# A change to a kernel

A Trainium2 kernel in raw Bass. Each change is traced through the code before it is run; then its result is given, and at the end why.

## The inputs

From the reference program:

~~~python
kernel_name = 'mk_seq_preln_d2_jaxref_r8_31c526'
~~~

The reference program's inputs, by name, type and shape:

~~~text
L0_attn_x: float32 [2, 1024, 128]
L0_attn_Wq: float32 [128, 128]
L0_attn_bq: float32 [128]
L0_attn_Wk: float32 [128, 128]
L0_attn_bk: float32 [128]
L0_attn_Wv: float32 [128, 128]
L0_attn_bv: float32 [128]
L0_attn_Wo: float32 [128, 128]
L0_attn_bo: float32 [128]
L0_ffn_w_gate: float32 [352, 128]
L0_ffn_w_up: float32 [352, 128]
L0_ffn_w_down: float32 [128, 352]
L1_attn_log_A: float32 [128, 32]
L1_attn_B_w: float32 [32, 128]
L1_attn_B_b: float32 [32]
L1_attn_C_w: float32 [32, 128]
L1_attn_C_b: float32 [32]
L1_attn_D_skip: float32 [128]
L1_attn_dt_w: float32 [128, 128]
L1_attn_dt_b: float32 [128]
L1_ffn_gate_w: float32 [128, 8]
L1_ffn_w1: float32 [8, 128, 512]
L1_ffn_b1: float32 [8, 512]
L1_ffn_w2: float32 [8, 512, 128]
L1_ffn_b2: float32 [8, 128]
~~~

## The kernel

This version passes the check below. Parts that the changes do not touch are left out, as marked.

~~~python
from contextlib import ExitStack
import numpy as np
import concourse.bass as bass
from concourse import mybir
F32 = mybir.dt.float32
BF16 = mybir.dt.bfloat16
F32R = mybir.dt.float32r
I32 = mybir.dt.int32
ALU = mybir.AluOpType
ACT = mybir.ActivationFunctionType
AX = mybir.AxisListType
P = 128
BATCH = 2
SEQ = 1024
TOKENS = BATCH * SEQ
D = 128
TILES = TOKENS // P
BANK = 512
CHUNKS = TOKENS // BANK
EPS = 1e-5
HEADS = 16
HD = D // HEADS
QUAD = 4
PASSES = BATCH * HEADS // QUAD
# ... lines 25 to 28 left out
ROWS = 96
ATT_SCALE = 1.0 / float(np.sqrt(np.float32(HD)))
# ... lines 31 to 36 left out
BELOW = float(np.nextafter(np.float32(1.0), np.float32(0.0)))
# ... lines 38 to 40 left out
PAIRS = TILES // 2
FFN = 352
PEEL = 12
RING = 4
QB = 16
NSTATE = 32
ROUNDS = NSTATE // RING
TURNED_FROM = 3
EXPERTS = 8
# ... lines 50 to 56 stand in the diff
def build_kernel(nc, i, out):
    ctx = ExitStack()
    def sb(name, shape, dt=F32):
        return ctx.enter_context(nc.sbuf_tensor(name, shape, dt))
    def sem(name):
        return ctx.enter_context(nc.semaphore(name))
    with ctx:
        ps = ctx.enter_context(nc.psum_tensor("ps", [P, 8, BANK], F32))
        x = sb("x", [P, TILES, D])
        xc = sb("xc", [P, TILES, D])
        sq = sb("sq", [P, TILES, D])
        xt = sb("xt", [P, TOKENS])
        ident = sb("ident", [P, P])
        stat = sb("stat", [P, 4, TILES])
# ... lines 71 to 76 stand in the diff
        wd_t = sb("wd_t", [P, 3, D])
        wdt = sb("wdt", [P, D])
        wbc = sb("wbc", [P, 2, D])
# ... lines 80 to 83 left out
        wgate = sb("wgate", [P, EXPERTS])
        b1r = sb("b1r", [EXPERTS * HT, P])
        b2 = sb("b2", [EXPERTS, D])
        tri = sb("tri", [P, EXPERTS, EXPERTS])
        ssm_t = sb("ssm_t", [P, 3, D])
        b1t = sb("b1t", [P, EXPERTS * (HT + 1)])
        first = sb("first", [P, EXPERTS])
        phase = ExitStack()
        def sb(name, shape, dt=F32):
            return phase.enter_context(nc.sbuf_tensor(name, shape, dt))
        w4 = sb("w4", [P, 4, D])
        perm = sb("perm", [P, 2, P])
        cos = sb("cos", [P, SEQ])
        sin = sb("sin", [P, SEQ])
        rot = sb("rot", [P, 2, 3, BANK])
# ... lines 99 to 104 stand in the diff
        prob = sb("prob", [P, 8, BANK])
        vq = [sb(f"vq{n}", [P, KT, QUAD, VW]) for n in range(SETS)]
        v = sb("v", [P, PASSES, KT, QC])
# ... lines 108 to 119 left out
        den = sb("den", [P, BATCH, HEADS * SEQ // P])
        rden = sq[:].rearrange("p (b t) c -> p b (t c)", b=BATCH)
# ... lines 122 to 132 left out
        cbr = sb("cbr", [P, RING, SEQ])
        abar = sb("abar", [P, RING, SEQ])
        hst = sb("hst", [P, RING, SEQ])
        hc = sb("hc", [P, RING, SEQ])
        dtx = sb("dtx", [P, TOKENS])
        ln_u = sb("ln_u", [P, SEQ])
        a_neg = sb("a_neg", [P, NSTATE])
        dt = sb("dt", [P, TOKENS])
        zt = sb("zt", [P, TOKENS])
# ... lines 142 to 144 left out
        dtxt = sb("dtxt", [P, BATCH, KT, D])
        bt = sb("bt", [P, BATCH, KT, NSTATE])
# ... lines 147 to 154 left out
        w12_h2, w12_l2 = (sb(w, [P, 2, HIDDEN], F32R) for w in ("w12_h2", "w12_l2"))
        over("over_hc", 2 * RING * SEQ - 2 * TOKENS - 4 * HIDDEN)
        comb_t = sb("comb_t", [EXPERTS, TOKENS])
        over("over_ln_u_a_neg", SEQ + NSTATE)
        gate = sb("gate", [P, 2, TOKENS])
# ... lines 160 to 163 left out
        over("over_bt", BATCH * KT * NSTATE)
        w12_h, w12_l = ([sb(f"{w}{n}", [P, 2, HIDDEN], F32R) for n in range(2)] + [late] for w, late in (("w12_h", w12_h2), ("w12_l", w12_l2)))
        lg = sb("lg", [P, TILES, EXPERTS])
        key = sb("key", [P, 2, TILES, EXPERTS])
        is01 = sb("is01", [P, 2, TILES, EXPERTS])
        top = sb("top", [P, 8, TILES])
        comb = sb("comb", [P, TILES, EXPERTS])
# ... lines 171 to 174 left out
        c_dram = nc.dram_tensor("c_dram", (EXPERTS, TOKENS), F32, kind="Internal").ap()
# ... lines 176 to 201 left out
        s_fill = sem("s_fill")
# ... lines 203 to 229 left out
        s_quant = sem("s_quant")
# ... lines 231 to 242 left out
        s_dtw = sem("s_dtw")
        s_zps = sem("s_zps")
# ... lines 245 to 250 stand in the diff
        s_bp2 = sem("s_bp2")
        s_bp3 = sem("s_bp3")
        s_rest3 = sem("s_rest3")
        s_bc = sem("s_bc")
# ... lines 255 to 262 left out
        s_c_out = [sem(f"s_c_out{n}") for n in range(BATCH)]
        s_c = [sem(f"s_c{n}") for n in range(RING)]
        s_dbx = sem("s_dbx")
        s_scan = sem("s_scan")
        s_hc = sem("s_hc")
        s_y3 = sem("s_y3")
        s_selb = sem("s_selb")
        s_lgps = sem("s_lgps")
        s_diff = sem("s_diff")
        s_ediff = sem("s_ediff")
        s_comb = sem("s_comb")
        s_combt_ps = sem("s_combt_ps")
        s_combt = sem("s_combt")
# ... lines 276 to 278 left out
        s_moe = sem("s_moe")
# ... lines 280 to 282 left out
        s_w_h = sem("s_w_h")
        s_w_l = sem("s_w_l")
# ... lines 285 to 288 left out
        s_gate = [sem(f"s_gate{n}") for n in range(2)]
# ... lines 290 to 292 left out
        count = {"dve": 0, "pool": 0}
        def dve_step(ins):
            count["dve"] += 1
            ins.then_inc(s_v1, 1)
            nc.vector.wait_ge(s_v1, count["dve"])
        def pool_step(ins):
            count["pool"] += 1
            ins.then_inc(s_p1, 1)
            nc.gpsimd.wait_ge(s_p1, count["pool"])
        def bc(ap2, n):
            return ap2.unsqueeze(2).to_broadcast([ap2.shape[0], ap2.shape[1], n])
        PIECES = ((0, 0), (0, 1), (1, 1), (1, 0), (2, 0), (2, 1), (3, 0), (3, 1))
        def part(u, n):
# ... lines 306 to 311 stand in the diff
            return m >= TURNED_FROM and (m % 3 != 0 if 12 <= m < NSTATE else m % 4 != 2)
        def unit_of(m):
# ... lines 314 to 319 stand in the diff
        BT_BANK, BACK_BANK = (6, 4), (4, 5, 0, 1)
        Z_BANK, B_BANK, C_BANK = (3, 3, 4, 6), (2, 2, 7, 4), (1, 0, 5, 7)
        def norm_dve_a(k, h, between=None):
            a, b = h * TILES // 2, (h + 1) * TILES // 2
            dve_step(nc.vector.tensor_reduce(stat[:, 0, a:b], x[:, a:b, :], AX.X, ALU.add))
# ... lines 325 to 328 left out
            nc.vector.scalar_tensor_tensor(xc[:, a:b, :], bc(stat[:, 0, a:b], D), -1.0 / D, x[:, a:b, :],
                                           ALU.mult, ALU.add).then_inc(s_centred, 1)
        def norm_dve_var(k, h):
            a, b = h * TILES // 2, (h + 1) * TILES // 2
            nc.vector.wait_ge(s_squared, 2 * k + h + 1 - 2 * (k >= 2))
            nc.vector.tensor_reduce(stat[:, 2, a:b], sq[:, a:b, :], AX.X, ALU.add).then_inc(s_var, 1)
        def norm_dve_scale(k, h):
            a, b = h * TILES // 2, (h + 1) * TILES // 2
# ... lines 337 to 341 left out
        def norm_dve_mean(k, h):
            a, b = h * TILES // 2, (h + 1) * TILES // 2
            dve_step(nc.vector.tensor_reduce(stat[:, 0, a:b], x[:, a:b, :], AX.X, ALU.add))
            nc.vector.tensor_scalar(stat[:, 1, a:b], stat[:, 0, a:b], -1.0 / D, None, ALU.mult).then_inc(s_centred, 1)
        def norm_act(k, h):
            a, b = h * TILES // 2, (h + 1) * TILES // 2
# ... lines 348 to 354 left out
        def spread_act(k, h):
            a, b = h * TILES // 2, (h + 1) * TILES // 2
# ... lines 357 to 364 left out
        def scale_act(k, h):
            a, b = h * TILES // 2, (h + 1) * TILES // 2
# ... lines 367 to 373 left out
        def norm_pool(k, h):
            a, b = h * TILES // 2, (h + 1) * TILES // 2
# ... lines 376 to 379 left out
            pool_step(nc.gpsimd.tensor_scalar(stat[:, 3, a:b], stat[:, 2, a:b], 1.0 / D, EPS, ALU.mult, ALU.add))
            ins = nc.gpsimd.tensor_tensor(stat[:, 3, a:b], stat[:, 3, a:b], expo[:, a:b], ALU.pow)
            if (k, h) in ((1, 1), (2, 0)):
                pool_step(ins)
                ins = nc.gpsimd.tensor_tensor(stat[:, 0, a:b], stat[:, 1, a:b], stat[:, 3, a:b], ALU.mult)
# ... lines 385 to 402 left out
        HID_PIECE = (2, 4, 5, 6)
# ... lines 404 to 407 left out
        def quant(n, src, dst, ready, free=None, scaled=None, rounded=None, before_last=None):
# ... lines 409 to 412 left out
            if n >= 2:
                nc.vector.wait_ge(s_quant, n - 1)
# ... lines 415 to 430 left out
            nc.vector.tensor_tensor(blocks(dst), blocks(q), bc(blk[:, 1], QB), ALU.mult).then_inc(s_quant, 1)
# ... lines 432 to 438 left out
        def _(sp):
# ... lines 440 to 450 left out
            for b, t in (("bv", bv_all), ("bo", bo_all)):
                sp.dma_start(t[:], i["L0_attn_" + b].rearrange("(o c) -> o c", o=1).to_broadcast([P, D])).then_inc(s_const, 16)
            def fill_set(n):
                for k, t in enumerate((qs[n], ks[n])):
                    sp.dma_start(t[PROD:ROWS].rearrange("n f (a h) t -> n (f a) (h t)", h=2), fill[:, k]).then_inc(s_set[n], 16)
# ... lines 456 to 482 left out
            def store_parts(u, groups):
# ... lines 484 to 486 left out
                for g in groups:
                    sp.dma_start(dst[4 * (c // 2) + g, c % 2].rearrange("n c t -> c n t"),
                                 part_rows(u, slice(QC * g, QC * g + QC))).then_inc(s_parts_out[u], 16)
            def load_heads(it, p, f):
                for h in range(QUAD):
                    q, k = (t[bass.ds(it, 1), f].rearrange("o n (d h) t -> (o n d) h t", h=QUAD)[0:2 * HD, h]
                            for t in (q_dram, k_dram))
                    sp.dma_start(km[p][32 * h:32 * h + 32, f], k.unsqueeze(0).to_broadcast([2, 2 * HD, BANK])).then_inc(s_qm[p], 16)
                    for a in range(2):
                        sp.dma_start(qm[p][32 * h + 16 * a:32 * h + 16 * a + 16, f],
                                     q[HD * a:HD * a + HD].unsqueeze(0).to_broadcast([2, HD, BANK])).then_inc(s_qm[p], 16)
            def load_q(it, p, f, done):
                sp.dma_start(qs[p][0:PROD, f], q_dram[bass.ds(it, 1), f].rearrange(
                    "o n (d h) t -> (o n d) (h t)", h=QUAD).unsqueeze(1).to_broadcast([PARTS * HD, PARTS, QUAD * BANK])).then_inc(done, 16)
# ... lines 501 to 518 left out
            sp.wait_ge(s_fill, 1)
# ... lines 520 to 570 left out
            def load_denominators(b):
# ... lines 572 to 575 left out
                sp.dma_start(rden[STORED[b], b], r_dram[b, 0:heads].unsqueeze(1).to_broadcast([heads, HD, SEQ])).then_inc(s_num, 16)
# ... lines 577 to 593 left out
            def load_expert(e, p):
                sp.dma_start(w12[p][:, 0], i["L1_ffn_w1"][bass.ds(e, 1)].rearrange("o c h -> c (o h)")).then_inc(s_w12[p], 16)
                sp.dma_start(w12[p][:, 1].rearrange("p (t c) -> p t c", c=D),
                             i["L1_ffn_w2"][bass.ds(e, 1)].rearrange("o (t p) c -> p (o t) c", p=P)).then_inc(s_w12[p], 16)
            def load_gate(e, p):
                sp.dma_start(gate[:, p], c_dram[bass.ds(e, 1)].to_broadcast([P, TOKENS])).then_inc(s_gate[p], 16)
# ... lines 600 to 639 stand in the diff
                    next_expert(e + 2)
            ov = out.rearrange("b (t p) c -> p (b t) c", p=P)
            for c in range(CHUNKS):
# ... lines 643 to 646 left out
        def _(pool):
            nc.gpsimd.memset(zero[:], 0.0)
            nc.gpsimd.memset(none_b[:], 0.0)
# ... lines 650 to 655 stand in the diff
            pool.wait_ge(s_rstd, 2)
            for n in range(SETS):
                ins = nc.gpsimd.memset(vq[n][:], 1.0)
            pool_step(ins)
            def third_part(u):
# ... lines 661 to 663 left out
                nc.gpsimd.tensor_tensor(part(u, 2), rest[:, b], part(u, 1), ALU.subtract).then_inc(s_part3, 1)
            for u in range(2 * CHUNKS):
# ... lines 666 to 669 left out
                nc.gpsimd.tensor_tensor(rest[:, b], rot[:, b, 2], part(u, 0), ALU.subtract).then_inc(s_rest, 1)
# ... lines 671 to 691 left out
            def outflow(m):
                pool.wait_ge(s_scan, m + 1)
                pool.wait_ge(s_c[m % RING], 16 * (m // RING + 1))
                if m >= RING:
                    pool.wait_ge(s_y3, m - RING + 1)
                nc.gpsimd.tensor_tensor(hc[:, m % RING], hst[:, m % RING], cbr[:, m % RING], ALU.mult).then_inc(s_hc, 1)
            def upper_weights(e):
# ... lines 699 to 702 left out
                nc.gpsimd.tensor_tensor(w12_h[e % 3][:], w12[p], zero[:].unsqueeze(2).to_broadcast([P, 2, HIDDEN]),
                                        ALU.subtract).then_inc(s_w_h, 1)
            def lower_weights(e):
                p = e % 2
                pool.wait_ge(s_w_h, e + 1)
                nc.gpsimd.tensor_tensor(w12_l[e % 3][:], w12[p], w12_h[e % 3][:].bitcast(F32), ALU.subtract).then_inc(s_w_l, 1)
            pool.wait_ge(s_normed, 6)
            for m in range(BATCH * NSTATE - 1):
# ... lines 711 to 713 left out
                if m == 22:
                    lower_weights(0)
                if m == 41:
# ... lines 717 to 726 stand in the diff
        @block.scalar
        def _(act):
# ... lines 729 to 750 left out
            def one_pass(it, first, earlier, between={}):
                for s in range(STEPS):
                    if s in between:
                        between[s]()
                    for j in range(4):
# ... lines 756 to 759 left out
                        nc.scalar.activation(prob[:, n % 8], ps[:, 4 + (first + n) % 3], ACT.Exp,
# ... lines 761 to 796 left out
            def evacuated(p):
                g, m = divmod(p, 2)
                w = slice(m * 2 * FFN, (m + 1) * 2 * FFN)
# ... lines 800 to 824 left out
            def z_projected(c):
                w = slice(c * BANK, (c + 1) * BANK)
                act.wait_ge(s_zps, 3 * c + 1)
                nc.scalar.activation(zt[:, w], ps[:, Z_BANK[c]], ACT.Identity, bias=cols[:, 0:1]).then_inc(s_z, 1)
# ... lines 829 to 831 left out
            def softplus_exp(b):
                w = slice(b * SEQ, (b + 1) * SEQ)
                act.wait_ge(s_z, 2 * (b + 1))
                nc.scalar.activation(dt[:, w], zt[:, w], ACT.Abs).then_inc(s_e, 1)
                act.wait_ge(s_e, 2 * b + 1)
                nc.scalar.activation(dt[:, w], dt[:, w], ACT.Exp, scale=-1.0).then_inc(s_e, 1)
            def first_parts(b):
                w = slice(b * SEQ, (b + 1) * SEQ)
# ... lines 840 to 850 stand in the diff
                nc.scalar.activation(bcp[64:P, w], bc32[64:P, 0, w], ACT.Copy).then_inc(s_bp2, 1)
            def factors(m):
                b, n = divmod(m, NSTATE)
                if m >= RING:
                    act.wait_ge(s_scan, m - RING + 1)
                nc.scalar.activation(abar[:, m % RING], dt[:, b * SEQ:(b + 1) * SEQ], ACT.Exp,
# ... lines 857 to 865 left out
            def skipped(b):
                w = slice(b * SEQ, (b + 1) * SEQ)
                act.wait_ge(s_dt, 2 * b + 1)
                nc.scalar.activation(zt[:, w], xt[:, w], ACT.Copy, scale=cols[:, 3:4]).then_inc(s_skip, 1)
# ... lines 870 to 881 left out
            nc.scalar.activation(b1t[:], ps[:, 0, 3 * D:3 * D + EXPERTS * (HT + 1)], ACT.Copy).then_inc(s_dtw, 1)
# ... lines 883 to 892 left out
            nc.scalar.activation(a_neg[:], log_a[:], ACT.Exp).then_inc(s_a, 1)
# ... lines 894 to 897 left out
            second_parts(0)
            act.wait_ge(s_a, 2)
            act.wait_ge(s_dt, 1)
# ... lines 901 to 915 left out
            z_projected(3)
            softplus_exp(1)
# ... lines 918 to 926 stand in the diff
                                     ACT.Copy).then_inc(s_combt, 1)
            for m in range(5, BATCH * NSTATE):
                if turned(m):
                    scaled(m)
# ... lines 931 to 944 stand in the diff
                if m == 22:
                    turned_b(1)
                if m == 41:
                    norm_act(3, 0)
# ... lines 949 to 956 stand in the diff
                act.wait_ge(s_l2, m + 1)
                for h in range(HT):
# ... lines 959 to 963 left out
                    if h % 2:
                        act.wait_ge(s_gelu, HT * (m + 1) + h + 1)
                        nc.scalar.activation(act_h[:, m % 2, h - 1:h + 1], act_t[:, m % 2, h - 1:h + 1],
# ... lines 967 to 980 stand in the diff
        def _(dve):
            nc.vector.memset(ps[:, 7], 0.0).then_inc(s_o, 1)
# ... lines 983 to 991 left out
            def values(g):
                b, k0 = divmod(4 * g, KT)
                dve.wait_ge(s_v_ps, g + 1)
                for j in range(4):
                    ins = nc.vector.tensor_tensor(v[:, 4 * b:4 * b + 4, k0 + j, :],
                                                  ps[:, g, j * P:(j + 1) * P].rearrange("p (q c) -> p q c", c=QC),
                                                  bv_all[:].rearrange("p (q c) -> p q c", c=QC), ALU.add)
                ins.then_inc(s_v, 1)
            for u in range(2 * CHUNKS):
# ... lines 1001 to 1009 left out
                nc.vector.scalar_tensor_tensor(rot[:, b, 0], ps[:, 4 + 2 * b], bperm[:, 0, kind:kind + 1],
                                               cos[:, t0:t0 + BANK], ALU.add, ALU.mult)
                ins = nc.vector.scalar_tensor_tensor(rot[:, b, 1], ps[:, 5 + 2 * b], bperm[:, 1, kind:kind + 1],
                                                     sin[:, t0:t0 + BANK], ALU.add, ALU.mult)
                ins.then_inc(s_rope_read, 1)
                dve.wait_ge(s_rope_read, u + 1)
                nc.vector.tensor_tensor(rot[:, b, 2], rot[:, b, 0], rot[:, b, 1], ALU.add).then_inc(s_rope, 1)
# ... lines 1017 to 1020 left out
            def maxima(it):
                whole = isinstance(it, int) and it == 0
                for half in range(2):
# ... lines 1024 to 1043 left out
                    nc.vector.tensor_tensor(nmax_p[:, 16:32], nmax[:, half], nmax_p[:, 0:16], ALU.subtract).then_inc(s_mstep, 1)
# ... lines 1045 to 1053 left out
            def add_bias(b):
                for g in (2 * b, 2 * b + 1):
                    ins = nc.vector.tensor_tensor(x[:, 4 * g:4 * g + 4, :], x[:, 4 * g:4 * g + 4, :],
# ... lines 1057 to 1062 left out
            def divide_late(half):
# ... lines 1064 to 1070 left out
                else:
                    dve.wait_ge(s_o, 2 * PASSES)
                    dve_step(nc.vector.transpose(turned, o_sb[:, 0, :]))
                dve_step(nc.vector.reciprocal(cells[:, :, HD], cells[:, :, HD]))
                dve_step(nc.vector.tensor_tensor(cells[:, :, 0:HD], cells[:, :, 0:HD], bc(cells[:, :, HD], HD), ALU.mult))
                nc.vector.transpose(late[:, half * BANK:(half + 1) * BANK], turned).then_inc(s_late, 1)
            def attention_out(b):
                for g in (2 * b, 2 * b + 1):
                    dve.wait_ge(s_y, g + 1)
                    nc.vector.tensor_tensor(x[:, 4 * g:4 * g + 4, :], x[:, 4 * g:4 * g + 4, :],
                                            ps[:, 4 * b + g % 2, :].rearrange("p (t c) -> p t c", c=D), ALU.add).then_inc(s_res, 1)
# ... lines 1082 to 1096 left out
            def hidden(g, halfway=None, multiplied=None, **order):
                for m in range(2):
# ... lines 1099 to 1101 left out
                    w = slice(m * 2 * FFN, (m + 1) * 2 * FFN)
# ... lines 1103 to 1107 left out
                quant(HID_PIECE[g], hid[:, g % 2], hid_q[:, g % 2], (s_hid, 2 * g + 2), **order)
            def down(g):
                dve.wait_ge(s_down, g + 1)
                nc.vector.tensor_tensor(x[:, 4 * g:4 * g + 4, :], x[:, 4 * g:4 * g + 4, :],
                                        ps[:, 7].rearrange("p (t c) -> p t c", c=D), ALU.add).then_inc(s_res, 1)
# ... lines 1113 to 1123 left out
            def bc_projected(c):
                w = slice(c * BANK, (c + 1) * BANK)
                for n in range(1 + c // 2):
                    dve.wait_ge(s_zps, 3 * c + n + 2)
                    nc.vector.tensor_scalar(bc32[:, n, w], ps[:, (B_BANK, C_BANK)[n][c]], cols[:, 1 + n:2 + n], None, ALU.add).then_inc(s_bc, 1)
# ... lines 1129 to 1135 stand in the diff
                nc.vector.tensor_tensor(bc32[64:P, 0, w], bc32[64:P, 0, w], bcp[64:P, w], ALU.subtract).then_inc(s_rest3, 1)
# ... lines 1137 to 1148 stand in the diff
                nc.vector.tensor_tensor(dtx[:, w], dt[:, w], xt[:, w], ALU.mult).then_inc(s_dt, 1)
            def b_lost(b):
                w = slice(b * SEQ, (b + 1) * SEQ)
                dve.wait_ge(s_bp2, b + 1)
                nc.vector.tensor_tensor(bcp[96:P, w], bc32[96:P, 0, w], bcp[96:P, w], ALU.subtract).then_inc(s_bp3, 1)
            def inflow(m):
# ... lines 1155 to 1158 left out
                nc.vector.tensor_tensor(inflow_ps(m), dtx[:, b * SEQ:(b + 1) * SEQ].rearrange("p (k t) -> p k t", k=2),
                                        inflow_ps(m), ALU.mult).then_inc(s_dbx, 1)
            def scan(m):
# ... lines 1162 to 1166 left out
                if m >= RING:
                    dve.wait_ge(s_hc, m - RING + 1)
                nc.vector.tensor_tensor_scan(hst[:, m % RING], abar[:, m % RING], inflow_ps(m).rearrange("p k t -> p (k t)"),
                                             0.0, ALU.mult, ALU.add).then_inc(s_scan, 1)
            def add_scanned(b):
                dve.wait_ge(s_y3, NSTATE * (b + 1))
                nc.vector.tensor_tensor(x_half(x, b), x_half(x, b), ps[:, 6:8].rearrange("p k t -> p (k t)"),
                                        ALU.add).then_inc(s_res, 1)
# ... lines 1175 to 1182 left out
            dve.wait_ge(s_bc, BC_DONE[0])
            softplus_lost(0)
# ... lines 1185 to 1191 left out
            dve.wait_ge(s_dt, 2)
# ... lines 1193 to 1199 left out
            scan(2)
            scan(3)
            bc_projected(2)
# ... lines 1203 to 1208 stand in the diff
                nc.vector.tensor_tensor(xl[:, w], ps[:, 4 + c % 2], xh[:, w].bitcast(F32), ALU.subtract).then_inc(s_xl, 1)
            def pick_two(b):
                t = slice(8 * b, 8 * b + 8)
                row = lambda n: bc(top[:, n, t], EXPERTS)
                order = first[:].unsqueeze(1).to_broadcast([P, 8, EXPERTS])
                dve.wait_ge(s_lgps, b + 1)
                dve_step(nc.vector.tensor_copy(lg[:, t], ps[:, 4, 0:8 * EXPERTS].rearrange("p (t e) -> p t e", e=EXPERTS)))
                left = lg[:, t]
                for n in range(2):
                    dve_step(nc.vector.tensor_reduce(top[:, n, t], left, AX.X, ALU.max))
                    dve_step(nc.vector.tensor_tensor(key[:, n, t], left, row(n), ALU.is_equal))
                    dve_step(nc.vector.tensor_tensor(key[:, n, t], key[:, n, t], order, ALU.mult))
                    dve_step(nc.vector.tensor_reduce(top[:, 6 + n, t], key[:, n, t], AX.X, ALU.max))
                    dve_step(nc.vector.tensor_tensor(is01[:, n, t], key[:, n, t], row(6 + n), ALU.is_equal))
                    if n == 0:
                        dve_step(nc.vector.scalar_tensor_tensor(comb[:, t], is01[:, 0, t], FAR_BELOW, lg[:, t], ALU.mult, ALU.add))
                        left = comb[:, t]
                nc.vector.tensor_tensor(top[:, 2, t], top[:, 1, t], top[:, 0, t], ALU.subtract).then_inc(s_diff, 1)
            def gates(b):
                t = slice(8 * b, 8 * b + 8)
                dve.wait_ge(s_ediff, b + 1)
                dve_step(nc.vector.tensor_scalar(top[:, 4, t], top[:, 3, t], 1.0, None, ALU.add))
                dve_step(nc.vector.reciprocal(top[:, 4, t], top[:, 4, t]))
                dve_step(nc.vector.tensor_tensor(top[:, 5, t], top[:, 3, t], top[:, 4, t], ALU.mult))
                for n in range(2):
                    ins = nc.vector.tensor_tensor(is01[:, n, t], is01[:, n, t], bc(top[:, 4 + n, t], EXPERTS), ALU.mult)
                dve_step(ins)
                nc.vector.tensor_tensor(comb[:, t], is01[:, 0, t], is01[:, 1, t], ALU.add).then_inc(s_comb, 1)
            for m in range(5, BATCH * NSTATE):
# ... lines 1238 to 1251 stand in the diff
                if m == 20:
                    dve_step(nc.vector.tensor_reduce(first[:], tri[:], AX.X, ALU.add))
                    dve_step(nc.vector.tensor_scalar(first[:], first[:], -1.0, float(EXPERTS), ALU.mult, ALU.add))
# ... lines 1255 to 1261 left out
                if m == 49:
                    lower_x(0)
# ... lines 1264 to 1269 stand in the diff
                for h in (0, 2):
                    dve.wait_ge(s_act_h, 2 * m + h // 2 + 1)
                    nc.vector.tensor_tensor(act_l[:, m % 2, h:h + 2], act_t[:, m % 2, h:h + 2],
                                            act_h[:, m % 2, h:h + 2].bitcast(F32), ALU.subtract).then_inc(s_act_l, 1)
# ... lines 1274 to 1280 stand in the diff
                if e == EXPERTS - 1:
                    nc.vector.scalar_tensor_tensor(term[:, c], ps[:, 6 + m % 2], shift, gate[:, e % 2, w], ALU.add, ALU.mult).then_inc(s_moe, 1)
                    return
                if e == 0:
                    nc.vector.scalar_tensor_tensor(acc[:, w], ps[:, 6 + m % 2], shift, gate[:, 0, w], ALU.add, ALU.mult).then_inc(s_moe, 1)
                    return
                nc.vector.scalar_tensor_tensor(term[:, 0], ps[:, 6 + m % 2], shift, gate[:, e % 2, w], ALU.add, ALU.mult).then_inc(s_term, 1)
                dve.wait_ge(s_term, sum(unit_of(j)[0] > 0 for j in range(m + 1)))
                nc.vector.tensor_tensor(acc[:, w], acc[:, w], term[:, 0], ALU.add).then_inc(s_moe, 1)
            def add_experts(c):
                dve.wait_ge(s_back, c + 1)
                nc.vector.tensor_tensor(x[:, 4 * c:4 * c + 4, :], x[:, 4 * c:4 * c + 4, :],
                                        ps[:, BACK_BANK[c]].rearrange("p (t c) -> p t c", c=D), ALU.add).then_inc(s_final, 1)
            last = BATCH * NSTATE - 1
            dve.wait_ge(s_c[last % RING], 16 * (last // RING + 1))
            dve.wait_ge(s_y3, last - RING + 1)
# ... lines 1297 to 1303 stand in the diff
            second_parts(1)
            norm_dve_var(3, 1)
            combine(0)
            norm_dve_scale(3, 1)
            second_parts(2)
            combine(1)
            lower_x(2)
            second_parts(3)
            combine(2)
            lower_x(3)
            second_parts(4)
# ... lines 1315 to 1322 stand in the diff
            for c in range(2):
                add_experts(c)
            combine(UNITS - 1)
            for c in range(2, CHUNKS):
# ... lines 1327 to 1332 stand in the diff
                                 ident[:] if order == 2 else perm[:, order],
                                 start=True, stop=True, is_transpose=True)
# ... lines 1335 to 1340 stand in the diff
            def project_in(u):
                c, kind = PIECES[u]
# ... lines 1343 to 1375 left out
            def score_pair(it, p, u):
                half, qt, kk, pair = u // 16, u % 16 // 4, u % 4 // 2, u % 2
                pe.wait_ge(s_max, 32 * it + u - 1)
                for n in range(2):
                    rows = slice(32 * (2 * pair + n), 32 * (2 * pair + n + 1))
# ... lines 1381 to 1459 left out
            def turn_weights():
                pe.wait_ge(s_quant, 1)
# ... lines 1462 to 1485 left out
            def turn_hidden(g):
                pe.wait_ge(s_quant, HID_PIECE[g] + 1)
# ... lines 1488 to 1507 left out
            def turn_first_x():
                pe.wait_ge(s_quant, 2)
# ... lines 1510 to 1521 left out
            pe.wait_ge(s_quant, X_PIECE[1] + 1)
# ... lines 1523 to 1535 left out
            nc.tensor.transpose(ps[:, 0, 3 * D + EXPERTS * HT:3 * D + EXPERTS * (HT + 1)], b2[:],
                                ident[0:EXPERTS, 0:EXPERTS]).then_inc(s_dtw_ps, 1)
            def project(c):
                pe.wait_ge(s_xt, 8 + c // 2 * 2 + 2)
                for n, bank in enumerate((Z_BANK[c], B_BANK[c], C_BANK[c])):
                    if c in (1, 3):
                        if (c, n) == (1, 0):
                            pe.wait_ge(s_z, 1)
                        elif (c, n) == (1, 1):
                            pe.wait_ge(s_bc, 1)
                        elif (c, n) == (3, 1):
                            pe.wait_ge(s_z, 3)
                        elif (c, n) == (3, 2):
                            pe.wait_ge(s_bc, 3)
# ... lines 1550 to 1563 left out
            def fill(m):
# ... lines 1565 to 1580 left out
            def turn_dtx(b):
                pe.wait_ge(s_dt, 2 * (b + 1))
                for half in range(2):
                    for k in range(4 * half, 4 * half + 4):
                        mm = nc.tensor.transpose(ps[:, 4 + half, k % 4 * P:(k % 4 + 1) * P],
                                                 dtx[:, b * SEQ + k * P:b * SEQ + (k + 1) * P], ident[:])
# ... lines 1587 to 1594 left out
            def clear_total(b):
                if b:
                    pe.wait_ge(s_res, 8 + b)
                for k in range(2):
                    nc.tensor.matmul(ps[:, 6 + k], none_b[:, 0:1].to_broadcast([P, P]), bcp[:, b * SEQ + k * BANK:b * SEQ + (k + 1) * BANK],
                                     start=True, stop=False)
            def total(m):
                b, n = divmod(m, NSTATE)
                pe.wait_ge(s_hc, m + 1)
                if n == 0:
                    clear_total(b)
                    pe.wait_ge(s_skip, b + 1)
                    for k in range(KT):
                        nc.tensor.matmul(ps[:, 6 + k // 4, k % 4 * P:(k % 4 + 1) * P], zt[:, b * SEQ + k * P:b * SEQ + (k + 1) * P], ident[:],
                                         start=False, stop=False, is_transpose=True)
                for k in range(KT):
                    mm = nc.tensor.matmul(ps[:, 6 + k // 4, k % 4 * P:(k % 4 + 1) * P], hc[:, m % RING, k * P:(k + 1) * P], ident[:],
                                          start=False, stop=(n == NSTATE - 1 and k % 4 == 3), is_transpose=True)
                mm.then_inc(s_y3, 1)
            LAG = RING + 1
            fill(0)
            fill(1)
            turn_dtx(0)
            turn_b(0)
            fill(2)
# ... lines 1620 to 1622 left out
            fill(3)
            project(2)
            fill(4)
            project(3)
            def logits(b):
                pe.wait_ge(s_xt, 12 + 2 * b + 2)
                pe.wait_ge(s_xl, 2 * b + 2)
                for t in range(8 * b, 8 * b + 8):
                    mm = nc.tensor.matmul(ps[:, 4, t % 8 * EXPERTS:(t % 8 + 1) * EXPERTS], xt[:, t * P:(t + 1) * P], wgate[:],
                                          start=True, stop=True)
                mm.then_inc(s_lgps, 1)
            def turn_gates(b):
                pe.wait_ge(s_comb, b + 1)
                for t in range(8):
                    mm = nc.tensor.transpose(ps[0:EXPERTS, 4 + t // 4, (t % 4) * P:(t % 4 + 1) * P], comb[:, 8 * b + t, :], ident[:])
                mm.then_inc(s_combt_ps, 1)
            for m in range(LAG, BATCH * NSTATE):
                if m == NSTATE:
                    pe.wait_ge(s_bp3, 2)
                fill(m)
                if m == LAG:
                    pe.wait_ge(s_z, CHUNKS)
                    pe.wait_ge(s_bc, BC_DONE[1])
# ... lines 1646 to 1650 left out
                if m == 48:
                    turn_pe(3, 0, 4)
# ... lines 1653 to 1658 stand in the diff
                nc.tensor.matmul(dst, w_l, r_h, start=start, stop=False)
                nc.tensor.matmul(dst, w_h, r_l, start=False, stop=False)
                return nc.tensor.matmul(dst, w_h, r_h, start=False, stop=stop)
            def first_product(m, halves=(0, 1)):
                e, c = unit_of(m)
                p = e % 3
                w = slice(c * BANK, (c + 1) * BANK)
                pe.wait_ge(s_w_l, e + 1)
                pe.wait_ge(s_xl, c + 1)
                for h in range(2 * halves[0], 2 * halves[-1] + 2):
                    pe.wait_ge(s_gelu, HT * m + h + 1)
                    cols = slice(h * P, (h + 1) * P)
                    split_product(ps[:, h], w12_h[p][:, 0, cols], w12_l[p][:, 0, cols], xh[:, w], xl[:, w],
                                  True, True).then_inc(s_l1, 1)
            def second_product(m):
                p = unit_of(m)[0] % 3
                pe.wait_ge(s_moe, m + 1)
                for h in range(HT):
                    if h % 2 == 0:
                        pe.wait_ge(s_act_l, 2 * m + h // 2 + 1)
                    cols = slice(h * D, (h + 1) * D)
                    mm = split_product(ps[:, 6 + m % 2], w12_h[p][:, 1, cols], w12_l[p][:, 1, cols],
                                       act_h[:, m % 2, h], act_l[:, m % 2, h], h == 0, h == HT - 1)
                mm.then_inc(s_l2, 1)
            def turn_acc(c):
                pe.wait_ge(s_moe, 2 + UNITS - 2 * CHUNKS + c + 1)
                if c >= 2:
                    pe.wait_ge(s_gelu, HT * UNITS + c - 1)
                nc.tensor.matmul(ps[:, BACK_BANK[c]], none_b[:, 0:1].to_broadcast([P, P]), bcp[:, 0:BANK], start=True, stop=False)
# ... lines 1688 to 1690 left out
            def turn_term(c):
                pe.wait_ge(s_moe, 2 + UNITS - CHUNKS + c + 1)
# ... lines 1693 to 1696 left out
            pe.sem_inc(s_l2, 2)
            pe.wait_ge(s_scan, BATCH * NSTATE)
            first_product(0, (0,))
# ... lines 1700 to 1718 stand in the diff
                    turn_acc(0)
                    turn_acc(1)
                if m == UNITS - 2:
# ... lines 1722 to 1727 left out
def constants():
    f32 = np.float32
    inv = f32(1.0) / np.power(f32(10000.0), np.arange(0, HD, 2, dtype=f32) / f32(HD)).astype(f32)
    ang = (np.arange(SEQ, dtype=f32)[:, None] * inv[None, :]).astype(f32).astype(np.float64)
    ang = np.concatenate([ang, ang], axis=-1).T
    sign = np.where(np.arange(HD) % 2 == 0, -1.0, 1.0)[:, None]
    order = np.arange(P).reshape(HEADS // QUAD, QUAD, HD).transpose(0, 2, 1).ravel()
    perm = np.zeros((2, P, P), f32)
    perm[0, order, np.arange(P)] = 1
    perm[1, order ^ 1, np.arange(P)] = 1
    sel = np.zeros((P, NSTATE), f32)
    for part in (0, 64, 96):
        sel[part + np.arange(NSTATE), np.arange(NSTATE)] = 1
    tri = np.tril(np.ones((EXPERTS, EXPERTS), f32), -1)
    return {
        "ident": np.eye(P, dtype=f32),
        "perm": perm,
        "sel": sel,
        "tri": np.broadcast_to(tri, (P, EXPERTS, EXPERTS)).copy(),
        "cos": np.tile(np.cos(ang), (HEADS, 1)).astype(f32)[order],
        "sin": np.tile(np.sin(ang) * sign, (HEADS, 1)).astype(f32)[order],
    }
def kernel(**inputs):
# ... lines 1751 to 1754 left out
    for name, a in {**inputs, **constants()}.items():
        a = np.ascontiguousarray(a)
        arrays["in_" + name] = a
        aps[name] = nc.dram_tensor("in_" + name, a.shape, mybir.dt.from_np(a.dtype), kind="ExternalInput").ap()
    out = nc.dram_tensor("out_x", (BATCH, SEQ, D), F32, kind="ExternalOutput").ap()
# ... lines 1760 to 1762 left out
~~~

## The check

Each version is built for the chip and then run in the instruction-level simulator with its race detector on. The run must end, and the outputs must be finite and agree with the reference within bounds. A version can fail by a data race, a semaphore race, a deadlock, NaN or inf, wrong values, a read of memory that it has not written, or a refusal by the build. The simulator fills memory that was never written with NaN and refuses most reads of bytes that still belong to an earlier tile.

## Change 1, to the kernel above

~~~diff
--- before.py
+++ after.py
@@ -50,7 +50,8 @@
 HIDDEN = 512
 HT = HIDDEN // P
 UNITS = EXPERTS * CHUNKS
-FIRST_UNITS = ((0, 0), (0, 1), (1, 0), (1, 1), (0, 2), (0, 3), (1, 2), (1, 3))
+EARLY = 3
+FIRST_UNITS = tuple((e, 2 * b + c) for b in range(BATCH) for e in range(EARLY) for c in range(2))
 FAR_BELOW = -3.0e38
 WF = 6 * D + FFN
 QMAX = 4 * FFN
@@ -71,6 +72,7 @@
         zero = sb("zero", [P, 2])
         none_b = sb("none_b", [P, 2], BF16)
         expo = sb("expo", [P, TILES])
+        euler = sb("euler", [P, TILES // 2])
         wf = sb("wf", [P, WF])
         wfq = sb("wfq", [P, WF])
         wgu_t = sb("wgu_t", [P, 2, FFN])
@@ -99,6 +101,7 @@
         rest = sb("rest", [P, 2, BANK])
         parts = sb("parts", [P, 6, PARTS, BANK], BF16)
         fill = sb("fill", [4 * (ROWS - PROD), 2, 2 * BANK], BF16)
+        blank = fill[:, 0, 0:BANK]
         stacks = [[sb(f"{w}{n}", [ROWS, 2, QUAD, BANK], BF16) for w in ("qs", "ks")] for n in reversed(range(SETS))][::-1]
         qs, ks = ([pair[n] for pair in stacks] for n in range(2))
         qm, km = ([sb(f"{w}{n}", [P, 2, BANK], BF16) for n in range(SETS)] for w in ("qm", "km"))
@@ -245,6 +248,7 @@
         s_z = sem("s_z")
         s_e = sem("s_e")
         s_u = sem("s_u")
+        s_lost = sem("s_lost")
         s_ln = sem("s_ln")
         s_dt = sem("s_dt")
         s_bp = sem("s_bp")
@@ -306,6 +310,10 @@
             return parts[:, u, n] if u < 6 else num_b[:, (PARTS * (u - 6) + n) * BANK:(PARTS * (u - 6) + n + 1) * BANK]
         def part_rows(u, rows):
             return parts[rows, u] if u < 6 else num_b[rows, PARTS * (u - 6) * BANK:PARTS * (u - 5) * BANK].rearrange("c (n t) -> c n t", t=BANK)
+        def grown(b):
+            return ps[:, 4:6].rearrange("p k t -> p (k t)") if b else dtx[:, 0:SEQ]
+        def logs(b):
+            return ps[:, 4:6].rearrange("p k t -> p (k t)") if b else ln_u[:]
         def inflow_ps(m):
             return ps[:, 2 * (m % 2):2 * (m % 2) + 2, :]
         def turned(m):
@@ -314,6 +322,10 @@
             return FIRST_UNITS[m] if m < len(FIRST_UNITS) else divmod(m, CHUNKS)
         def last_unit(e):
             return max(m for m in range(UNITS) if unit_of(m)[0] == e)
+        def gate_loads(e, b):
+            if e < EARLY:
+                return ((1, 3), (1, 2), (2, 4))[e][b]
+            return e // 2 + (3 if e % 2 == 0 else 2)
         def turned_before(m):
             return sum(turned(j) for j in range(m))
         BC_DONE = (2, 6)
@@ -600,40 +612,50 @@
             sp.wait_ge(s_wft_ps, 1)
             load_expert(0, 0)
             load_expert(1, 1)
+            def next_expert(e):
+                sp.wait_ge(s_w_l, e - 1)
+                load_expert(e, e % 2)
             def load_c(m):
                 if m >= RING:
                     sp.wait_ge(s_hc, m - RING + 1)
                 b, n = divmod(m, NSTATE)
                 sp.dma_start(cbr[:, m % RING], s_dram[b, n:n + 1].to_broadcast([P, SEQ])).then_inc(s_c[m % RING], 16)
-            for b in range(BATCH):
+            def store_c(b):
                 if b:
                     sp.wait_ge(s_bc, BC_DONE[1])
                 else:
                     sp.wait_ge(s_cc, 2)
                 sp.dma_start(s_dram[b], bc32[0:NSTATE, 1, b * SEQ:(b + 1) * SEQ]).then_inc(s_c_out[b], 16)
-                if b == 0:
-                    sp.wait_ge(s_c_out[0], 16)
-                    sp.wait_ge(s_quant, HID_PIECE[3] + 1)
-                    for m in range(RING):
-                        load_c(m)
-            sp.wait_ge(s_c_out[1], 16)
-            for m in range(RING, BATCH * NSTATE):
+            store_c(0)
+            sp.wait_ge(s_c_out[0], 16)
+            sp.wait_ge(s_quant, HID_PIECE[3] + 1)
+            for m in range(BATCH * NSTATE):
+                if m == NSTATE // 2:
+                    store_c(1)
+                if m == NSTATE - 4:
+                    next_expert(2)
+                if m == NSTATE:
+                    sp.wait_ge(s_c_out[1], 16)
                 load_c(m)
+            def load_half_gate(e, b):
+                w = slice(b * SEQ, (b + 1) * SEQ)
+                sp.dma_start(gate[:, e % 2, w], c_dram[e:e + 1, w].to_broadcast([P, SEQ])).then_inc(s_gate[e % 2], 16)
             def first_gates(b):
                 w = slice(b * SEQ, (b + 1) * SEQ)
                 sp.wait_ge(s_combt, b + 1)
                 sp.dma_start(c_dram[:, w], comb_t[:, w]).then_inc(s_comb_out, 16)
                 sp.wait_ge(s_comb_out, 16 * (b + 1))
                 for e in range(2):
-                    sp.dma_start(gate[:, e, w], c_dram[e:e + 1, w].to_broadcast([P, SEQ])).then_inc(s_gate[e], 16)
-            def next_expert(e):
-                sp.wait_ge(s_w_l, e - 1)
-                load_expert(e, e % 2)
+                    load_half_gate(e, b)
             first_gates(0)
-            next_expert(2)
             next_expert(3)
+            sp.wait_ge(s_moe, 2 + FIRST_UNITS.index((0, 1)) + 1)
+            load_half_gate(2, 0)
             first_gates(1)
-            for e in range(2, EXPERTS):
+            next_expert(4)
+            sp.wait_ge(s_moe, 2 + FIRST_UNITS.index((0, 3)) + 1)
+            load_half_gate(2, 1)
+            for e in range(EARLY, EXPERTS):
                 sp.wait_ge(s_moe, 2 + last_unit(e - 2) + 1)
                 load_gate(e, e % 2)
                 if e + 2 < EXPERTS:
@@ -650,6 +672,7 @@
             nc.gpsimd.memset(wo_late[:], 0.0)
             nc.gpsimd.memset(fill[:, 0], 0.0)
             nc.gpsimd.memset(fill[:, 1], 1.0).then_inc(s_fill, 1)
+            nc.gpsimd.memset(euler[:], float(np.exp(1.0)))
             pool_step(nc.gpsimd.memset(expo[:], -0.5))
             for h in range(2):
                 norm_pool(0, h)
@@ -717,10 +740,12 @@
                     norm_pool(3, 0)
             upper_weights(1)
             lower_weights(1)
-            pool.wait_ge(s_hc, BATCH * NSTATE)
+            pool.wait_ge(s_y3, BATCH * NSTATE - 2)
             upper_weights(2)
             lower_weights(2)
             norm_pool(3, 1)
+            pool.wait_ge(s_diff, 2)
+            nc.gpsimd.tensor_tensor(top[:, 3, 8:16], euler[:], top[:, 2, 8:16], ALU.pow).then_inc(s_ediff, 1)
             for e in range(3, EXPERTS):
                 upper_weights(e)
                 lower_weights(e)
@@ -840,11 +865,10 @@
                 act.wait_ge(s_bc, BC_DONE[b])
                 nc.scalar.activation(bcp[:, w], bc32[:, 0, w], ACT.Copy).then_inc(s_bp, 1)
             def softplus_ln(b):
-                w = slice(b * SEQ, (b + 1) * SEQ)
                 act.wait_ge(s_u, b + 1)
                 if b:
-                    act.wait_ge(s_dt, 2 * b)
-                nc.scalar.activation(ln_u[:], dtx[:, w], ACT.Ln).then_inc(s_ln, 1)
+                    act.wait_ge(s_lost, b + 1)
+                nc.scalar.activation(logs(b), grown(b), ACT.Ln).then_inc(s_ln, 1)
             def second_parts(b):
                 w = slice(b * SEQ, (b + 1) * SEQ)
                 act.wait_ge(s_rest3, b + 1)
@@ -918,9 +942,9 @@
             def turn_and_round(g):
                 turn_act(3, g, 4 + g % 2)
                 nc.scalar.activation(xh[:, g * BANK:(g + 1) * BANK], ps[:, 4 + g % 2], ACT.Copy).then_inc(s_xh, 1)
-            def second_gate(b):
-                act.wait_ge(s_diff, b + 1)
-                nc.scalar.activation(top[:, 3, 8 * b:8 * b + 8], top[:, 2, 8 * b:8 * b + 8], ACT.Exp).then_inc(s_ediff, 1)
+            def second_gate():
+                act.wait_ge(s_diff, 1)
+                nc.scalar.activation(top[:, 3, 0:8], top[:, 2, 0:8], ACT.Exp).then_inc(s_ediff, 1)
             def turned_gates(b):
                 act.wait_ge(s_combt_ps, b + 1)
                 nc.scalar.activation(comb_t[:, b * SEQ:(b + 1) * SEQ].rearrange("e (g t) -> e g t", t=BANK), ps[0:EXPERTS, 4:6],
@@ -931,14 +955,14 @@
                 if m == NSTATE:
                     act.wait_ge(s_dt, 3)
                 factors(m)
-                if m == 6:
+                if m == 7:
                     softplus_ln(1)
                 if m == 10:
                     first_parts(1)
-                if m == 14:
-                    second_parts(1)
                 if m == 16:
                     skipped(1)
+                if m == 17:
+                    second_parts(1)
                 if m == 20:
                     turned_dtx(1, 0)
                     turned_dtx(1, 1)
@@ -949,8 +973,9 @@
                 if m == 51:
                     turn_and_round(0)
                     turn_and_round(1)
-                if m == 60:
-                    second_gate(0)
+                if m == 58:
+                    second_gate()
+            turned_gates(0)
             act.sem_inc(s_gelu, HT)
             def unit(m, halfway=None):
                 e, c = unit_of(m)
@@ -967,14 +992,10 @@
                                              ACT.Copy).then_inc(s_act_h, 1)
             for m in range(UNITS):
                 unit(m, (lambda: turn_and_round(2)) if m == 3 else None)
-                if m == 0:
-                    turned_gates(0)
                 if m == 1:
                     norm_act(3, 1)
                 if m == 3:
                     turn_and_round(3)
-                if m == 4:
-                    second_gate(1)
                 if m == 6:
                     turned_gates(1)
         @block.vector
@@ -1129,7 +1150,9 @@
             def softplus_u(b):
                 w = slice(b * SEQ, (b + 1) * SEQ)
                 dve.wait_ge(s_e, 2 * b + 2)
-                nc.vector.tensor_scalar(dtx[:, w], dt[:, w], 1.0, None, ALU.add).then_inc(s_u, 1)
+                if b:
+                    dve.wait_ge(s_bc, BC_DONE[1])
+                nc.vector.tensor_scalar(grown(b), dt[:, w], 1.0, None, ALU.add).then_inc(s_u, 1)
             def b_rest(b):
                 w = slice(b * SEQ, (b + 1) * SEQ)
                 dve.wait_ge(s_bp, b + 1)
@@ -1137,12 +1160,13 @@
             def softplus_lost(b):
                 w = slice(b * SEQ, (b + 1) * SEQ)
                 dve.wait_ge(s_u, b + 1)
-                dve_step(nc.vector.scalar_tensor_tensor(dt[:, w], dtx[:, w], 1.0, dt[:, w], ALU.subtract, ALU.subtract))
+                nc.vector.scalar_tensor_tensor(dt[:, w], grown(b), 1.0, dt[:, w], ALU.subtract, ALU.subtract).then_inc(s_lost, 1)
+                dve.wait_ge(s_lost, b + 1)
             def softplus_dt(b):
                 w = slice(b * SEQ, (b + 1) * SEQ)
                 dve.wait_ge(s_ln, b + 1)
-                dve_step(nc.vector.tensor_tensor(dt[:, w], ln_u[:], dt[:, w], ALU.subtract))
-                nc.vector.scalar_tensor_tensor(dt[:, w], zt[:, w], 0.0, dt[:, w], ALU.max, ALU.add).then_inc(s_dt, 1)
+                dve_step(nc.vector.tensor_tensor(logs(b), logs(b), dt[:, w], ALU.subtract))
+                nc.vector.scalar_tensor_tensor(dt[:, w], zt[:, w], 0.0, logs(b), ALU.max, ALU.add).then_inc(s_dt, 1)
             def inflow_factor(b):
                 w = slice(b * SEQ, (b + 1) * SEQ)
                 dve.wait_ge(s_dt, 2 * b + 1)
@@ -1203,6 +1227,7 @@
             scan(4)
             bc_projected(3)
             softplus_u(1)
+            softplus_lost(1)
             def lower_x(c):
                 w = slice(c * BANK, (c + 1) * BANK)
                 dve.wait_ge(s_xh, c + 1)
@@ -1238,14 +1263,12 @@
                 if m == NSTATE:
                     dve.wait_ge(s_dt, 2 * BATCH)
                 inflow(m)
-                if m == 6:
-                    softplus_lost(1)
                 scan(m)
-                if m == 8:
+                if m == 9:
                     softplus_dt(1)
-                if m == 10:
+                if m == 11:
                     inflow_factor(1)
-                if m == 13:
+                if m == 12:
                     b_rest(1)
                 if m == 18:
                     b_lost(1)
@@ -1264,6 +1287,8 @@
                     lower_x(1)
                 if m == 53:
                     pick_two(0)
+                if m == 59:
+                    gates(0)
             dve.sem_inc(s_moe, 2)
             dve.wait_ge(s_dtw, 2)
             def second_parts(m):
@@ -1274,7 +1299,7 @@
             def combine(m):
                 e, c = unit_of(m)
                 w = slice(c * BANK, (c + 1) * BANK)
-                dve.wait_ge(s_gate[e % 2], 16 * (1 + c // 2 if e < 2 else e // 2 + 2))
+                dve.wait_ge(s_gate[e % 2], 16 * gate_loads(e, c // 2))
                 dve.wait_ge(s_l2, m + 3)
                 dve.wait_ge(s_moe, m + 2)
                 shift = b1t[:, EXPERTS * HT + e:EXPERTS * HT + e + 1]
@@ -1297,7 +1322,6 @@
             dve.wait_ge(s_scan, last + 1)
             dve.wait_ge(s_hc, last)
             nc.vector.tensor_tensor(hc[:, last % RING], hst[:, last % RING], cbr[:, last % RING], ALU.mult).then_inc(s_hc, 1)
-            gates(0)
             add_scanned(1)
             second_parts(0)
             norm_dve_a(3, 1)
@@ -1315,8 +1339,8 @@
             combine(3)
             pick_two(1)
             second_parts(5)
+            combine(4)
             gates(1)
-            combine(4)
             for m in range(6, UNITS):
                 second_parts(m)
                 combine(m - 1)
@@ -1327,6 +1351,11 @@
                 add_experts(c)
         @block.tensor
         def _(pe):
+            def keep_running(count):
+                for n in range(count):
+                    nc.tensor.matmul(ps[:, 3], none_b[0:ROWS, 0:1].to_broadcast([ROWS, P]), blank, start=True, stop=True)
+            pe.wait_ge(s_fill, 1)
+            keep_running(14)
             pe.wait_ge(s_w, 16 * N_W)
             for n, (w, order) in enumerate(((0, 0), (0, 1), (1, 0), (1, 1), (2, 2), (3, 2))):
                 nc.tensor.matmul(ps[:, 4 + n // 4, (n % 4) * D:(n % 4 + 1) * D], w4[:, w, :],
@@ -1335,6 +1364,7 @@
             for n in range(2):
                 mm = nc.tensor.matmul(ps[:, 5, 2 * D + 2 * n:2 * D + 2 * n + 2], perm[:, n], bqk[:], start=True, stop=True)
             mm.then_inc(s_wt_ps, 1)
+            keep_running(10)
             turn_pe(0, 0)
             turn_pe(0, 1)
             pe.wait_ge(s_wt, 3)
@@ -1653,6 +1683,8 @@
                     turn_pe(3, 1, 5)
                 if m == 53:
                     logits(0)
+                if m == 62:
+                    turn_gates(0)
             for m in range(BATCH * NSTATE - LAG, BATCH * NSTATE - 2):
                 total(m)
             def split_product(dst, w_h, w_l, r_h, r_l, start, stop):
@@ -1700,19 +1732,17 @@
             total(BATCH * NSTATE - 2)
             total(BATCH * NSTATE - 1)
             first_product(0, (1,))
-            turn_gates(0)
             first_product(1)
             pe.wait_ge(s_res, 8 + BATCH)
             for m in range(UNITS):
                 if m >= 1 and m + 1 < UNITS:
                     first_product(m + 1)
                 if m == 2:
-                    pe.wait_ge(s_combt, 1)
                     turn_pe(3, 2, 4)
                     turn_pe(3, 3, 5)
+                second_product(m)
                 if m == 3:
                     logits(1)
-                second_product(m)
                 if m == 5:
                     turn_gates(1)
                 if m == UNITS - 3:
~~~

### Trace

1. The hunks in order.
 - FIRST_UNITS becomes 12 units with EARLY = 3.
 - New SBUF `euler` [P, 8]. `blank` is a view of `fill`.
 - New semaphore s_lost. `grown` and `logs` put softplus batch 1 in PSUM banks 4 and 5.
 - `gate_loads`.
 - SP: store_c(1) moves to m = 16, next_expert(2) to m = 28, and half-gate loads for expert 2 appear.
 - Pool: `euler` memset, the hc wait replaced by s_y3 >= 62, and a pow that writes top[:,3,8:16].
 - ACT: softplus_ln at 7, second_parts at 17, second_gate at 58, turned_gates(0) before the units.
 - DVE: softplus_u, softplus_lost and softplus_dt, moves to 9, 11 and 12, gates(0) at 59, combine(4) before gates(1).
 - PE: keep_running on bank 3, turn_gates(0) at 62, `pe.wait_ge(s_combt, 1)` removed, logits(1) after second_product(3).

2. Unit order. FIRST_UNITS is (0,0),(0,1),(1,0),(1,1),(2,0),(2,1),(0,2),(0,3),(1,2),(1,3),(2,2),(2,3). Unit 12 is divmod(12,4) = (3,0). All 32 units occur once, and e = 0 comes first for each chunk, so `acc` is written before it is added to. The s_term wait counts units with e > 0 up to m, which follows this order.

3. Gate counts. Slot 0 loads: (0,b0) 16, (2,b0) 32, (0,b1) 48, (2,b1) 64, then e=4 at 80 and e=6 at 96. `gate_loads` gives (1,3), (2,4), 4//2+3 = 5 and 6. Slot 1: 16, 32, then e=3 at 48 (3//2+2 = 3), e=5 at 64, e=7 at 80. All match.

4. Can two DMAs in flight fill one s_gate count? The Trainium skill's DMA page warns of exactly that. Load (2,b0) is followed on slot 0 by (0,b1), which SP issues after s_combt >= 2. That needs s_comb 2, from gates(1), and DVE runs `combine(4)` first, which waits for 32. So (2,b0) has landed. Load (2,b1) waits s_moe >= 2+7+1 = 10; combine(7) waited for 48. Load e=3 waits for last_unit(1) = 9, and combine(9) waited for 32. e=4 waits for last_unit(2) = 11, which waited for 64. Each load is alone.

5. Overwrites of gate. (2,b0) replaces columns read by units 0 and 1, and s_moe >= 4 is 2 plus combine(0) and combine(1). (2,b1) replaces those of units 6 and 7, closed by 10. By the layout, `comb_t` lies on dtx and gate on dt and zt. turned_gates(0) and first_gates(0) touch only the batch 0 halves, whose last readers are in m < 32. The batch 1 halves are written after unit 4.

6. Softplus batch 1 in banks 4 and 5. Earlier tenants: project(2) uses Z bank 4 and C bank 5, project(3) uses B bank 4. `dve.wait_ge(s_bc, BC_DONE[1])` = 6 covers the B and C reads. s_e >= 4 comes from softplus_exp(1), behind z_projected(2) and (3) on ACT. DVE then writes, softplus_lost reads and raises s_lost to 2, ACT at m = 7 waits s_u 2 and s_lost 2 and writes in place, and DVE waits s_ln 2 at m = 9. There is no overlap of engines on a bank. turn_dtx(1) on the same banks waits s_dt >= 4, which follows softplus_dt(1).

7. Operands. scalar_tensor_tensor takes grown from PSUM and dt from SBUF; tensor_tensor takes logs and dt; the last takes zt and logs. Each has one PSUM tensor input and fp32 output, legal by the skill's PSUM page. The sum max(z,0) + (ln u - lost) is unchanged. For batch 0, `dve_step` stands between writing ln_u and reading it.

8. Could the moved steps block? DVE 9 needs ACT 7, whose factors need scan 3. b_rest at 12 needs first_parts at ACT 10. b_lost at 18 needs second_parts at ACT 17, which needs scan(13) and s_rest3 from DVE 12. skipped(1) at 16 needs s_dt 3 from DVE 9. The PE place of turn_dtx(1) is left out; ACT consumes it at 20, so nothing printed shows a cycle with s_dt 4 at DVE 11.

9. Gates of batch 0. pick_two(0) at DVE 53, second_gate at ACT 58 (needs scan 54), gates(0) at DVE 59, turn_gates(0) at PE 62 after s_comb 1, turned_gates(0) after ACT 63. Each needs only earlier trips, except `pick_two(0)`, which needs logits(0) from PE's trip 53. Banks 4 and 5: the logits in 4 and x in 5 were read by DVE before s_comb rose, so the transpose is ordered.

10. s_ediff has two writers now. Pool raises it only after s_diff 2, which DVE reaches after its wait for 1 in gates(0). gates(1) wants 2. No other increment can meet either wait. `euler` is [P,8], memset at the start with pool_step after it; both other operands are [P,8] too. The values are e to the power of the difference, as Exp gave.

11. The removed `pe.wait_ge(s_combt, 1)`: turn_pe(3,2,4) rewrites bank 4, which turned_gates(0) reads. At PE m = 2 first_product(3) has waited s_gelu >= 13, which needs an ACT Gelu after turned_gates(0). The skill states ScalarE is strict FIFO, so that read is over.

12. Expert 2's weights. w12_h2 and w12_l2 precede the pad `2 * RING * SEQ - 2 * TOKENS - 4 * HIDDEN`; after 2*TOKENS = 4096 words of hst they take hc words 0 to 2047, slots 0 and 1. Last readers are total(60) and total(61), and s_y3 >= 62 closes both. Had they lain in hst slots 0 and 1, hc 60 and 61 were already formed. next_expert(2) at SP 28 waits s_w_l 1 from Pool 22, whose C rows are issued. first_product(4) waits s_w_l 3, and Pool reaches that before waiting on s_diff 2.

13. The later cycle: pick_two(1) needs logits(1), behind second_product(3), which needs second_parts(3), ahead of lower_x(3) on DVE. combine(3) gets s_l2 from second_product(3). combine(4) gets its gate without first_gates(1). turn_gates(1) at PE 5 needs gates(1), whose DVE predecessor second_parts(5) has its products. combine(6) waits for 48, reachable after ACT unit 6. No circle.

14. store_c(1) at m = 16 waits s_bc 6, met before DVE trip 5; `sp.wait_ge(s_c_out[1], 16)` precedes load_c(32).

15. keep_running. `fill` has 4*(96-PROD) rows; with parts of 3 by 3 by 8, PROD is 72 and rows are 96 = ROWS. none_b and fill[:,0] are memset before the s_fill increment. Bank 3 gets 512 fp32 columns, with no other engine on it that early in printed lines; later PE groups overwrite it in order.

16. No fault was found. The riskiest new access is the shared s_gate[0] with half loads for experts 0 and 2, closed by combine(4) standing before gates(1). Remaining doubt lies in the left-out PE placements and overlays. The forecast is a pass.

Verdict before the run: it passes the check (chance of passing: 82 in 100).

### Result

The version passed the check.

## Why change 1 passed

A near version failed with a data race:

~~~text
RaceCondition: Single-core race (core 0)
WRITE(w12_h2) without proper synchronization with prior op READ(hc) which is PE instruction #2775, but this WRITE is only synchronized with PE instructions through #2774.
Prior Instruction I-9198 :  PE Matmult wait:S[s_hc]>=61 out=[dt.float32@ps_set+3072:[[4096, 128], [1, 128]]] in=[dt.float32@ident_set:[[128, 128], [1, 128]], dt.float32@hc_set:[[4096, 128], [1, 128]]] start_tensor_calc=False stop_tensor_calc=False is_transpose=True tile_size=(128, 128) tile_position=(0, 0) 
[cut]
~~~

From that version to this one:

~~~diff
--- before.py
+++ after.py
@@ -741,5 +741,5 @@
             upper_weights(1)
             lower_weights(1)
-            pool.wait_ge(s_hc, BATCH * NSTATE)
+            pool.wait_ge(s_y3, BATCH * NSTATE - 2)
             upper_weights(2)
             lower_weights(2)
~~~

The tightest place is `upper_weights(2)` on Pool, which writes `w12_h2` over `hc`. The pad gives 8192 - 4096 - 2048 = 2048 words after it. If 4096 words lie before, the first 1024 words of `hc` (slot 0) hold `w12_h2` and the next 1024 (slot 1) hold `w12_l2`. Their last readers are `total(60)` and `total(61)`.

The near version waited `s_hc` >= 64. That count says `hc` was formed, not that PE had read it. DVE forms the last slot after `s_y3` >= 60, so the wait covers PE only through `total(59)`. The message names the next read: `wait:S[s_hc]>=61` and `ps_set+3072` (6 x 512, bank 6) fit `total(60)`. This version waits `s_y3` >= 62, raised by the last transposes of `total(61)`.

The kernel before the change also had the `s_hc` wait. There `next_expert(2)` stood after `first_gates(0)`, whose `s_combt` came from `turn_gates(0)`, placed after `total(63)`. The load therefore likely carried the order, through a wait in `upper_weights` that is left out. The change moves the load to SP trip 28 and removes that cover. The rule comes from the message and the code: overwriting data that another engine reads needs the reader's completion; the producer's alone is not enough. A chip run is not run.

The trace in hindsight. Step 12 decided it: it placed `w12_h2` and `w12_l2` on `hc` slots 0 and 1, named `total(60)` and `total(61)` as last readers, and closed both with `s_y3` >= 62. The near version's message confirms `w12_h2` over `hc` and the `total(60)` read. Step 12 did not say why the old `s_hc` wait had been enough before the load moved. Step 16 named the `s_gate[0]` half loads as riskiest; the counts 16, 32, 48, 64, 80, 96 recount. Step 15 took PROD as 72 and bank 3 as free from left-out lines, step 8 left the place of `turn_dtx(1)` open, and step 12 leaned on left-out layout lines. The pass settles these for the simulator.

To carry over. When a load is moved earlier or a wait is exchanged before a write into reused memory, check that the remaining wait counts the last reader's completion, and not merely that the old data was produced.
